# A change to a kernel

A Trainium2 kernel in Tile for eight cores. Each change is traced through the code before it is run; then its result is given, and at the end why.

## The inputs

From the reference program:

~~~python
kernel_name = 'mk_adj_ffn_d1_adj_r2_a5049e'
~~~

The reference program's inputs, by name, type and shape, before any split over the cores:

~~~text
x: bfloat16 [10000, 128]
adj: bfloat16 [10000, 10000]
L0_gnn_item_feat: bfloat16 [10000, 128]
L0_gnn_W_item: bfloat16 [128, 128]
L0_gnn_b_item: bfloat16 [128]
L0_gnn_W_user: bfloat16 [128, 128]
L0_gnn_b_user: bfloat16 [128]
L0_ffn_gate_w: bfloat16 [128, 8]
L0_ffn_gate_b: bfloat16 [8]
L0_ffn_W1: bfloat16 [8, 128, 256]
L0_ffn_b1: bfloat16 [8, 256]
L0_ffn_W2: bfloat16 [8, 256, 128]
L0_ffn_b2: bfloat16 [8, 128]
~~~

## The kernel

This version passes the check below.

~~~python
from concourse import bass, mybir
from concourse.kernels.custom_comms.operand import get_peer_info
from concourse.libnrt import ArmIdentity, PhysicalAddress
BF = mybir.dt.bfloat16
F32 = mybir.dt.float32
U32 = mybir.dt.uint32
ALU = mybir.AluOpType
ACT = mybir.ActivationFunctionType
ET = mybir.EngineType
NBLK = 10
ROWS = 1250
QC = 2500
NB = 40
FS = 320
FO = 32
NCH = 4
CB = NB // NCH
RANKS = list(range(8))
GROUPS = [(0, 4), (4, 7), (7, 9), (9, 10)]
PHYS = {ArmIdentity(k, n=128).logical: k for k in range(128)}
def route(logical):
    return get_peer_info(PhysicalAddress.from_phys(PHYS[logical]), PhysicalAddress.from_phys(PHYS[logical - logical % 8]))
def input_shard_spec():
    ax = ("core_a", "core_b", "hbm")
    return {"x": (ax, None), "adj": (ax, None)}
def kernel(tc, ins, outs):
    nc = tc.nc
    adj, x, feat = ins["adj"], ins["x"], ins["L0_gnn_item_feat"]
    out = outs[0]
    with (
        tc.sbuf_pool(name="const", bufs=1) as cp,
        tc.sbuf_pool(name="tr", bufs=2) as tp,
        tc.sbuf_pool(name="work", bufs=3) as wp,
        tc.sbuf_pool(name="work2", bufs=2) as wp2,
        tc.psum_pool(name="pagg", bufs=2) as pagg,
        tc.psum_pool(name="pmisc", bufs=1) as pm,
        tc.psum_pool(name="ph", bufs=2) as ph,
    ):
        nat = [cp.tile([128, 4, 4, 640], BF, name=f"nat{i}") for i in range(3)]
        F = cp.tile([128, NB, FS], BF, name="F")
        xs = cp.tile([128, NBLK, 128], BF, name="xs")
        w1 = cp.tile([128, 8, 256], BF, name="w1")
        w2 = cp.tile([128, 8, 2, 128], BF, name="w2")
        every = [cp.tile([128, 8, b - a, 128], BF, name=f"every{a}") for a, b in GROUPS]
        def ob(blk):
            i, (a, _) = next((i, g) for i, g in enumerate(GROUPS) if g[0] <= blk < g[1])
            return every[i][:, 0, blk - a, :]
        xnT = cp.tile([128, NBLK, 128], BF, name="xnT")
        mv1 = cp.tile([128, NBLK, 2], F32, name="mv1")
        rs1 = cp.tile([128, NBLK], F32, name="rs1")
        b1 = cp.tile([128, 2, 8], F32, name="b1")
        sa = [cp.tile([128, 131], BF, name=f"sa{i}") for i in range(2)]
        cwp = [cp.tile([128, 128], BF, name=f"cwp{i}") for i in range(2)]
        ys = [pm.tile([128, 4, 128], F32, name=f"y{i}") for i in range(2)]
        y = lambda e: ys[e % 2][:, e // 2 % 4, :]
        bank = lambda name: pm.tile([128, 512], F32, name=name)
        W = lambda name, shape, dt=F32: wp.tile(shape, dt, name=name)
        def load_adj(blk, ch):
            n = nat[blk % 3]
            c0 = ch * CB * 64
            w = min(CB * 64, QC - c0)
            for g in range(4):
                col = g * QC + c0
                if blk < 9:
                    nc.sync.dma_start(
                        out=n[g * 32:g * 32 + 32, ch, :, :w],
                        in_=adj[:1152, col:col + w].rearrange("(r j b) c -> b j r c", j=32, b=9)[blk])
                else:
                    base = adj[1152:, col:col + w]
                    nc.sync.dma_start(
                        out=n[g * 32:g * 32 + 26, ch, :, :w],
                        in_=bass.AP(base.tensor, base.offset, [[10000, 26], [24 * 10000, 4], [1, w]]))
            if blk == 3:
                nc.sync.dma_start(out=w2[:, 2 * ch:2 * ch + 2],
                                  in_=ins["L0_ffn_W2"][2 * ch:2 * ch + 2].rearrange("e (p k) d -> p e k d", k=2))
        def load_feat(ch):
            b0 = ch * CB
            b1_ = min(b0 + CB, NB - 1)
            for g in range(4):
                src = feat[g * QC:(g + 1) * QC, :]
                nc.sync.dma_start(
                    out=F[g * 32:g * 32 + 32, b0:b1_, FO:FO + 256],
                    in_=src[b0 * 64:b1_ * 64, :].rearrange("(b i q) c -> i b (q c)", i=32, q=2))
                if ch == NCH - 1:
                    nc.sync.dma_start(
                        out=F[g * 32:g * 32 + 2, NB - 1, FO:FO + 256],
                        in_=src[39 * 64:, :].rearrange("(i q) c -> i (q c)", q=2))
        def small(name, shape, src):
            t = cp.tile(shape, BF, name=name)
            nc.gpsimd.dma_start(out=t[:], in_=src)
            return t
        Ts, Ps = {}, {}
        def transpose_unit(blk, ch):
            if ch == 0:
                Ts[blk] = tp.tile([128, NB, 4, 32], U32, name="T")
            n = nat[blk % 3][:].bitcast(U32)
            nc.vector.transpose(
                out=Ts[blk][:, ch * CB:(ch + 1) * CB].rearrange("p b r j -> p r b j"),
                in_=n[:, ch, :, :].rearrange("p r (b i) -> p r b i", i=32))
        def stream_unit(blk, b0, n_):
            if b0 == 0:
                Ps[blk] = pagg.tile([128, 512], F32, name="P")
            Tb = Ts[blk][:].rearrange("p b r j -> p b (r j)").bitcast(BF).rearrange("p b (u q) -> p b u q", q=2)
            for b in range(b0, b0 + n_):
                for q in range(2):
                    nc.tensor.matmul(
                        Ps[blk][:, q:q + 129], lhsT=Tb[:, b, :, q], rhs=F[:, b, FO - 1 + q * 129:FO - 1 + q * 129 + 129],
                        start=(b == 0 and q == 0), stop=(b == NB - 1 and q == 1), skip_group_check=True)
        prologue = tc.manual_schedule(engines={ET.PE, ET.DVE, ET.Activation, ET.Pool, ET.SP})
        prologue.__enter__()
        nc.vector.memset(F[:, NB - 1, :], 0.0)
        nc.vector.memset(F[:, :, FO - 1:FO], 1.0)
        nc.vector.memset(F[:, :, FO + 256:FO + 257], 1.0)
        warm = cp.tile([1, 8], F32, name="warm")
        nc.vector.memset(warm[:], 0.0)
        nc.scalar.activation(out=warm[:], in_=warm[:], func=ACT.Gelu)
        wi_n = cp.tile([128, 128], BF, name="wi_n")
        wu_n = cp.tile([128, 128], BF, name="wu_n")
        for ch in range(NCH):
            load_adj(0, ch)
            load_feat(ch)
            if ch == 0:
                nc.sync.dma_start(out=xs[:, :9, :], in_=x[:1152, :].rearrange("(p b) c -> p b c", b=9))
            if ch == 1:
                nc.sync.dma_start(out=wi_n[:], in_=ins["L0_gnn_W_item"][:, :])
                nc.sync.dma_start(out=wu_n[:], in_=ins["L0_gnn_W_user"][:, :])
        ones = cp.tile([128, 128], F32, name="ones")
        nc.vector.memset(ones[:], 1.0)
        nc.vector.memset(xs[:, 9, :], 0.0)
        wi_p = cp.tile([128, 2, 128], BF, name="wi_p")
        nc.vector.memset(wi_p[:], 0.0)
        gb8 = cp.tile([128, 8], BF, name="gb8")
        nc.vector.memset(gb8[:], 0.0)
        b2 = cp.tile([128, 128], BF, name="b2")
        nc.vector.memset(b2[:], 0.0)
        b1n = cp.tile([128, 256], BF, name="b1n")
        nc.vector.memset(b1n[:], 0.0)
        mhalf = cp.tile([128, NBLK], F32, name="mhalf")
        nc.vector.memset(mhalf[:], -0.5)
        nc.gpsimd.memset(nat[0][:, 3, :, QC - 1920:], 0.0)
        ident = cp.tile([128, 128], F32, name="ident")
        nc.gpsimd.affine_select(out=ident[:], in_=ones[:], pattern=[[-1, 128]], base=0,
                                channel_multiplier=1, compare_op=ALU.is_equal, fill=0.0)
        identb = cp.tile([128, 128], BF, name="identb")
        nc.scalar.copy(out=identb[:], in_=ident[:])
        row = lambda e: identb[:, e:e + 1].broadcast_to([128, 128])
        for r in range(4):
            nc.gpsimd.dma_start(out=xs[r * 32:r * 32 + 26, 9, :], in_=x[1152 + r * 24:1152 + r * 24 + 26, :])
        nc.gpsimd.dma_start(out=b1n[0:8, :], in_=ins["L0_ffn_b1"][:, :])
        nc.gpsimd.dma_start(out=wi_p[:, 0, 0:1], in_=ins["L0_gnn_b_item"][:, None])
        nc.gpsimd.dma_start(out=wi_p[:, 1, 126:127], in_=ins["L0_gnn_b_item"][:, None])
        nc.gpsimd.dma_start(out=wi_p[:, 1, 127:128], in_=ins["L0_gnn_b_user"][:, None])
        nc.gpsimd.dma_start(out=gb8[0:1, :], in_=ins["L0_ffn_gate_b"][None, :])
        gw_b = small("gw_b", [128, 8], ins["L0_ffn_gate_w"][:, :])
        nc.gpsimd.dma_start(out=b2[0:8, :], in_=ins["L0_ffn_b2"][:, :])
        for t in sa:
            nc.gpsimd.memset(t[:, 130:131], 1.0)
        for t in cwp:
            nc.gpsimd.memset(t[:], 0.0)
        for i in (1, 2):
            nc.gpsimd.memset(nat[i][:, 3, :, QC - 1920:], 0.0)
        wiT = cp.tile([128, 2, 128], BF, name="wiT")
        wuT = cp.tile([128, 128], BF, name="wuT")
        gw = cp.tile([128, 8], F32, name="gw")
        iota = cp.tile([128, 8], F32, name="iota")
        for ch in range(NCH):
            load_adj(1, ch)
        for ch in range(NCH):
            load_adj(2, ch)
            nc.sync.dma_start(out=w1[:, 2 * ch:2 * ch + 2], in_=ins["L0_ffn_W1"][2 * ch:2 * ch + 2].rearrange("e d h -> d e h"))
        def ln_stats(b0, b1_):
            for blk in range(b0, b1_):
                st = wp.tile([128, 6], F32, name="st1")
                nc.vector.bn_stats(out=st[:], in_=xs[:, blk, :])
                nc.vector.bn_aggr(out=mv1[:, blk, :], in_=st[:])
        def ln_x():
            for blk in range(NBLK):
                nc.vector.tensor_scalar(out=ob(blk), in0=xs[:, blk, :], scalar1=mv1[:, blk, 0:1],
                                        scalar2=rs1[:, blk:blk + 1], op0=ALU.subtract, op1=ALU.mult)
        def ln_xT(b0, b1_):
            ptb = bank("C")[:].bitcast(BF)
            for blk in range(b0, b1_):
                nc.tensor.transpose(ptb[:, (blk - b0) * 128:(blk - b0 + 1) * 128], ob(blk), identb[:])
            nc.scalar.copy(out=xnT[:, b0:b1_, :], in_=ptb[:, :(b1_ - b0) * 128])
        def setup_weights():
            ptb = bank("A")[:].bitcast(BF)
            nc.scalar.copy(out=wi_p[:, 0, 1:128], in_=wi_n[:, 0:127])
            nc.scalar.copy(out=wi_p[:, 1, 125:126], in_=wi_n[:, 127:128])
            for k in range(2):
                nc.tensor.transpose(ptb[:, k * 128:k * 128 + 128], wi_p[:, k, :], identb[:])
            nc.tensor.transpose(ptb[:, 256:384], wu_n[:], identb[:])
            for k in range(2):
                nc.tensor.transpose(ptb[:, 384 + 128 * k:512 + 128 * k], b1nv[:, k, :], identb[:])
            nc.scalar.copy(out=wiT[:].rearrange("p k c -> p (k c)"), in_=ptb[:, 0:256])
            nc.scalar.copy(out=wuT[:], in_=ptb[:, 256:384])
            nc.scalar.copy(out=b1[:], in_=ptb[:, 384:640].rearrange("p (k e) -> p k e", k=2)[:, :, 0:8])
            nc.scalar.mul(out=gb8[:], in_=gb8[:], mul=0.5)
            nc.scalar.mul(out=gw[:], in_=gw_b[:], mul=0.5)
        def rstd_x():
            nc.gpsimd.tensor_scalar(out=rs1[:], in0=mv1[:, :, 1], scalar1=1e-5, scalar2=None, op0=ALU.add)
            nc.gpsimd.tensor_tensor(out=rs1[:], in0=rs1[:], in1=mhalf[:], op=ALU.pow)
            for e in range(8):
                nc.gpsimd.memset(iota[:, e:e + 1], float(e))
        def prologue_step(g):
            if g == 0:
                ln_x()
            if g == 2:
                setup_weights()
            if g in (5, 6, 7):
                ln_xT((g - 5) * 4, min((g - 4) * 4, NBLK))
        b1nv = b1n[:].rearrange("e (p k) -> e k p", k=2)
        transpose_unit(0, 0)
        ln_stats(0, 8)
        transpose_unit(0, 1)
        ln_stats(8, 10)
        rstd_x()
        load_adj(3, 0)
        load_adj(3, 1)
        prologue.__exit__(None, None, None)
        w1v = w1[:].rearrange("d e (p k) -> d e k p", k=2)
        class Post:
            def __init__(self, blk):
                self.blk = blk
            def sums_out(self):
                nc.scalar.copy(out=sa[self.blk % 2][:, 0:130], in_=Ps[self.blk][:, 0:130])
            def sums_T(self):
                ptb = bank("A")[:].bitcast(BF)
                nc.tensor.transpose(ptb[:, 0:128], sa[self.blk % 2][:, 0:128], identb[:])
                nc.tensor.transpose(ptb[:, 128:256], sa[self.blk % 2][:, 3:131], identb[:])
                self.aT = W("aT", [128, 2, 128], BF)
                nc.scalar.copy(out=self.aT[:].rearrange("p k c -> p (k c)"), in_=ptb[:, 0:256])
            def gnn(self):
                self.p2 = bank("A")
                p2 = self.p2[:, 0:128]
                nc.tensor.matmul(p2, lhsT=xnT[:, self.blk, :], rhs=wuT[:], start=True, stop=False)
                for k in range(2):
                    nc.tensor.matmul(p2, lhsT=self.aT[:, k, :], rhs=wiT[:, k, :], start=False, stop=(k == 1))
            def resid(self):
                self.x1 = W("x1", [128, 128])
                nc.vector.scalar_tensor_tensor(out=self.x1[:], in0=self.p2[:, 0:128], scalar=0.0, in1=xs[:, self.blk, :],
                                               op0=ALU.max, op1=ALU.add)
            def stats(self):
                self.st = W("st", [128, 6])
                nc.vector.bn_stats(out=self.st[:], in_=self.x1[:])
            def aggr(self):
                self.mv = W("mv", [128, 2])
                nc.vector.bn_aggr(out=self.mv[:], in_=self.st[:])
            def rstd(self):
                self.rs = W("rs", [128, 1])
                nc.gpsimd.tensor_scalar(out=self.rs[:], in0=self.mv[:, 1:2], scalar1=1e-5, scalar2=None, op0=ALU.add)
                nc.gpsimd.tensor_tensor(out=self.rs[:], in0=self.rs[:], in1=mhalf[:, 0:1], op=ALU.pow)
            def norm(self):
                nm = W("nm", [128, 1])
                nc.gpsimd.tensor_scalar(out=nm[:], in0=self.mv[:, 0:1], scalar1=self.rs[:], scalar2=-1.0, op0=ALU.mult, op1=ALU.mult)
                self.xn = W("xn", [128, 128])
                nc.scalar.activation(out=self.xn[:], in_=self.x1[:], func=ACT.Identity, bias=nm[:], scale=self.rs[:])
            def norm_dve(self):
                self.xn = W("xn", [128, 128])
                nc.vector.tensor_scalar(out=self.xn[:], in0=self.x1[:], scalar1=self.mv[:, 0:1], scalar2=self.rs[:],
                                        op0=ALU.subtract, op1=ALU.mult)
            def norm_T(self, fast=False, at="A"):
                p3 = bank(at)
                nc.tensor.transpose(p3[:, 0:128], self.xn[:], ident[:])
                self.nT = W("nT", [128, 128])
                self.nTb = W("nTb", [128, 128], BF)
                if fast:
                    nc.vector.tensor_copy(out=self.nTb[:], in_=p3[:, 0:128])
                    nc.scalar.copy(out=self.nT[:], in_=p3[:, 0:128])
                else:
                    nc.scalar.copy(out=self.nT[:], in_=p3[:, 0:128])
                    nc.gpsimd.tensor_copy(out=self.nTb[:], in_=self.nT[:])
            def gate(self, at="C"):
                self.p4 = bank(at)
                nc.tensor.matmul(self.p4[:, 0:8], lhsT=row(0), rhs=gb8[:], start=True, stop=False)
                nc.tensor.matmul(self.p4[:, 0:8], lhsT=self.nT[:], rhs=gw[:], start=False, stop=True)
            def top(self):
                self.mx = W("mx", [128, 8])
                nc.vector.max(out=self.mx[:], in_=self.p4[:, 0:8])
            def top_i(self):
                self.ix = W("ix", [128, 8], U32)
                nc.vector.max_index(out=self.ix[:], in_max=self.mx[:], in_values=self.p4[:, 0:8])
            def tanh(self):
                self.th = W("th", [128, 8])
                nc.scalar.activation(out=self.th[:], in_=self.p4[:, 0:8], func=ACT.Tanh, scale=-1.0, bias=self.mx[:, 0:1])
            def mask(self, eng=None):
                eng = eng or nc.gpsimd
                ixf = W("ixf", [128, 2])
                eng.tensor_copy(out=ixf[:], in_=self.ix[:, 0:2])
                m0 = W("m0", [128, 8])
                eng.tensor_scalar(out=m0[:], in0=iota[:], scalar1=ixf[:, 0:1], scalar2=None, op0=ALU.is_equal)
                self.m = W("m1", [128, 8])
                eng.tensor_scalar(out=self.m[:], in0=iota[:], scalar1=ixf[:, 1:2], scalar2=None, op0=ALU.is_equal)
                eng.tensor_add(out=self.m[:], in0=self.m[:], in1=m0[:])
            def den(self):
                self.de = W("de", [128, 8])
                nc.vector.tensor_scalar(out=self.de[:], in0=self.th[:], scalar1=1.0, scalar2=None, op0=ALU.add)
            def den_r(self):
                nc.vector.reciprocal(out=self.de[:], in_=self.de[:])
            def exps(self):
                self.sm = W("sm", [128, 1])
                self.ex = W("ex", [128, 8])
                nc.vector.scalar_tensor_tensor(out=self.ex[:], in0=self.th[:], scalar=1.0, in1=self.de[:],
                                               op0=ALU.subtract, op1=ALU.mult, accum_out=self.sm[:])
            def sum_r(self):
                nc.vector.reciprocal(out=self.sm[:], in_=self.sm[:])
            def weights(self):
                self.cw = W("cw", [128, 8])
                nc.vector.scalar_tensor_tensor(out=self.cw[:], in0=self.ex[:], scalar=self.sm[:], in1=self.m[:],
                                               op0=ALU.mult, op1=ALU.mult)
            def weights_b(self, eng=None):
                (eng or nc.gpsimd).tensor_copy(out=cwp[self.blk % 2][:, 0:8], in_=self.cw[:])
            def weights_T(self, fast=False):
                ptb = bank("C")[:].bitcast(BF)
                nc.tensor.transpose(ptb[:, 0:128], cwp[self.blk % 2][:], identb[:])
                self.cT = W("cT", [128, 128], BF)
                if fast:
                    nc.vector.tensor_copy(out=self.cT[:], in_=ptb[:, 0:128])
                else:
                    nc.scalar.copy(out=self.cT[:], in_=ptb[:, 0:128])
            def bias2(self):
                self.p6 = bank("C")
                nc.tensor.matmul(self.p6[:, 0:128], lhsT=self.cT[:], rhs=b2[:], start=True, stop=True)
            def resid2(self):
                self.w = W("w", [128, 128])
                nc.vector.tensor_add(out=self.w[:], in0=self.p6[:, 0:128], in1=self.x1[:])
            def ffn1(self, e):
                if e == 0:
                    self.h1 = wp2.tile([128, 16, 128], BF, name="h1")
                hp = ph.tile([128, 4, 128], F32, name="hp")
                for k in range(2):
                    nc.tensor.matmul(hp[:, k, :], lhsT=w1v[:, e, k, :], rhs=self.nTb[:], start=True, stop=True)
                for k in range(2):
                    nc.scalar.activation(out=self.h1[:, 2 * e + k, :], in_=hp[:, k, :], func=ACT.Gelu, bias=b1[:, k, e:e + 1])
            def ffn1_bias(self, c4):
                hp = ph.tile([128, 4, 128], F32, name="hp")
                for k in range(4):
                    nc.tensor.matmul(hp[:, k, :], lhsT=b1nv[:, k % 2, :], rhs=row(c4 * 2 + k // 2),
                                     start=(k == 0), stop=False, skip_group_check=True)
                return hp
            def ffn1_pair(self, c4, hp):
                if c4 == 0:
                    self.h1 = wp2.tile([128, 16, 128], BF, name="h1")
                for k in range(4):
                    nc.tensor.matmul(hp[:, k, :], lhsT=w1v[:, c4 * 2 + k // 2, k % 2, :], rhs=self.nTb[:],
                                     start=False, stop=True, skip_group_check=True)
                nc.scalar.activation(out=self.h1[:, c4 * 4:c4 * 4 + 4, :], in_=hp[:], func=ACT.Gelu)
            def ffn2(self, e, y=y):
                for k in range(2):
                    nc.tensor.matmul(y(e), lhsT=self.h1[:, 2 * e + k, :], rhs=w2[:, e, k, :], start=(k == 0), stop=(k == 1))
            def scale(self, e):
                self.z = wp2.tile([128, 128], F32, name=f"z{e % 4}")
                nc.scalar.activation(out=self.z[:], in_=y(e), func=ACT.Identity, scale=self.cw[:, e:e + 1])
                self.zs = getattr(self, "zs", []) + [self.z]
            def add(self, e):
                nc.gpsimd.tensor_add(out=self.zs[e][:], in0=self.zs[e][:], in1=self.zs[e - 1][:])
            def finish(self):
                nc.gpsimd.tensor_add(out=ob(self.blk), in0=self.zs[7][:], in1=self.w[:])
            def acc(self, e, y=y):
                if e == 1:
                    self.v = W("v", [128, 128])
                    nc.vector.tensor_scalar(out=self.v[:], in0=y(e), scalar1=self.cw[:, e:e + 1], scalar2=None, op0=ALU.mult)
                else:
                    t = self.v if e % 2 else self.w
                    nc.vector.scalar_tensor_tensor(out=t[:], in0=y(e), scalar=self.cw[:, e:e + 1], in1=t[:],
                                                   op0=ALU.mult, op1=ALU.add)
                if e == 7:
                    nc.vector.tensor_add(out=ob(self.blk), in0=self.v[:], in1=self.w[:])
            def op(self, o, part):
                if part == 0:
                    if 18 <= o < 26: self.scale(o - 18)
                    if 20 <= o < 27: self.add(o - 19)
                    if o == 27: self.finish()
                if part == 1:
                    if o == 0: self.sums_out()
                    if o == 1: self.sums_T()
                    if o == 2: self.gnn()
                    if o == 3: self.resid()
                    if o == 4: self.stats()
                    if o == 5:
                        self.aggr()
                        self.rstd()
                    if o == 7: self.norm()
                    if o == 8: self.norm_T()
                    if o == 9: self.gate()
                    if o == 10: self.top()
                    if o == 11:
                        self.top_i()
                        self.tanh()
                    if o == 12:
                        self.mask()
                        self.den()
                    if o == 13: self.den_r()
                    if o == 14: self.exps()
                    if o == 15: self.sum_r()
                    if o == 16:
                        self.weights()
                        self.weights_b()
                    if o == 20: self.weights_T()
                    if o == 21: self.bias2()
                    if o == 22: self.resid2()
                if part == 2:
                    if 10 <= o < 18: self.ffn1(o - 10)
                    if 17 <= o < 25: self.ffn2(o - 17)
        def send(i):
            for arm in tc.SwitchCoreId([ET.Pool], n=128):
                r = arm.logical % 8
                if r:
                    to = route(arm.logical)
                    cc.remote_dma(every[i][:, r], every[i][:, 0], remote_sem=cc.sems[i], pid=to.peer_pid,
                                  routing_id=to.peer_routing_id, dma_engine_mask=to.peer_dma_mask)
                else:
                    cc.wait_entry_barrier(synchronizes=[every[i][:, 0]])
        def store(i):
            b0, b1_ = GROUPS[i]
            ranks = out[:, :].rearrange("(r i) c -> r i c", r=8)
            for arm in tc.SwitchCoreId([ET.Pool, ET.SP], n=128):
                if arm.logical % 8 == 0:
                    n = sum(route(arm.logical + q).peer_dma_mask.bit_count() for q in RANKS[1:])
                    cc.wait_inc(cc.sems[i], n, acquire=[every[i][:, 1:]])
                    if b1_ <= 9:
                        nc.sync.dma_start(
                            out=ranks[:, :1152].rearrange("r (p b) c -> p r b c", b=9)[:, :, b0:b1_],
                            in_=every[i][:])
                    else:
                        for g in range(4):
                            n_ = 24 if g < 3 else 26
                            nc.sync.dma_start(
                                out=ranks[:, 1152 + 24 * g:1152 + 24 * g + n_].rearrange("r j c -> j r c"),
                                in_=every[i][g * 32:g * 32 + n_, :, 0, :])
        posts = [Post(b) for b in range(NBLK)]
        with (
            tc.collective(replica_groups=[RANKS], shared_outs=[t[:] for t in every], sems=len(GROUPS)) as cc,
            tc.manual_schedule(engines={ET.PE, ET.DVE, ET.Activation, ET.Pool, ET.SP}),
        ):
            ahead = 1
            for g in range(8 * NBLK):
                k, sl = divmod(g, 8)
                def post(part):
                    for b in range(max(k - 4, 0), k):
                        posts[b].op(g - 8 * (b + 1), part)
                post(0)
                post(2)
                stream_unit(k, sl * 5, 5)
                if g % 2 == 0 or g == 37:
                    while ahead < min(g // 2 + (1 if 8 <= g < 37 else 2), NCH * NBLK - 1):
                        ahead += 1
                        n, ch = divmod(ahead, NCH)
                        transpose_unit(n, ch)
                        if n + 3 < NBLK:
                            load_adj(n + 3, ch)
                if g < 8:
                    prologue_step(g)
                post(1)
                if g == 60:
                    send(0)
                if g == 72:
                    store(0)
            p6, p7, p8, p9 = posts[6:]
            def pair(p, c4):
                p.ffn1_pair(c4, p.ffn1_bias(c4))
            p9.sums_out()
            p9.sums_T()
            p8.norm_T(fast=True, at="C")
            p7.ffn1(6)
            p7.weights()
            p7.weights_b(nc.vector)
            p6.op(24, 0)
            p6.op(24, 2)
            p9.gnn()
            p9.resid()
            p9.stats()
            p9.aggr()
            p9.rstd()
            p8.gate()
            p7.ffn1(7)
            p8.top()
            p8.top_i()
            pair(p8, 0)
            p8.tanh()
            for o in (25, 26, 27):
                p6.op(o, 0)
            p8.mask()
            for e in range(4):
                p7.ffn2(e)
            pair(p8, 1)
            p9.norm_dve()
            for e in range(4, 8):
                p7.ffn2(e)
            for e in range(4):
                p7.scale(e)
                if e:
                    p7.add(e)
            p9.norm_T(fast=True)
            p8.den()
            p8.den_r()
            p8.exps()
            pair(p8, 2)
            p9.gate(at="A")
            p8.sum_r()
            pair(p9, 0)
            p9.top()
            p8.weights()
            p9.top_i()
            p8.weights_b(nc.vector)
            p9.tanh()
            p9.mask()
            p7.weights_T(fast=True)
            p7.bias2()
            p7.resid2()
            pair(p8, 3)
            p9.den()
            for e in range(4, 8):
                p7.scale(e)
                p7.add(e)
            send(1)
            p7.finish()
            pair(p9, 1)
            p8.weights_T(fast=True)
            p8.bias2()
            p9.den_r()
            p8.resid2()
            y8 = [pagg.tile([128, 4, 128], F32, name="P") for _ in range(2)]
            y8 = (lambda t: lambda e: t[e // 4][:, e % 4, :])(y8)
            for e in range(4):
                p8.ffn2(e, y8)
            p9.exps()
            p8.acc(0, y8)
            p8.acc(1, y8)
            p9.sum_r()
            pair(p9, 2)
            p8.acc(2, y8)
            p9.weights()
            p8.acc(3, y8)
            p9.weights_b(nc.vector)
            for e in range(4, 8):
                p8.ffn2(e, y8)
            p9.weights_T(fast=True)
            p9.bias2()
            pair(p9, 3)
            for e in range(4, 8):
                p8.acc(e, y8)
            send(2)
            y9 = [*ys, bank("A")[:].rearrange("p (k c) -> p k c", c=128), ph.tile([128, 4, 128], F32, name="hp")]
            y9 = (lambda t: lambda e: t[e // 2][:, e % 2, :])(y9)
            for e in range(8):
                p9.ffn2(e, y9)
            p9.resid2()
            for e in range(8):
                p9.acc(e, y9)
            send(3)
            for i in (1, 2, 3):
                store(i)
~~~

## The check

Each version is built for the chip and then run in the instruction-level simulator with its race detector on. The run must end, and the outputs must be finite and agree with the reference within bounds. A version can fail by a data race, a semaphore race, a deadlock, NaN or inf, wrong values, a read of memory that it has not written, or a refusal by the build. The simulator fills memory that was never written with NaN and refuses most reads of bytes that still belong to an earlier tile. Tile gives a tile its slot at its first write; tiles of one tag take their slots in the order in which the code first writes them, while other ready work may be reordered; a deadlock over slots is found when the kernel is built. The race detector takes semaphore waits and drains, with what follows from them, as order. Queue order serves between TensorE's matmuls and transposes, except in the row-tile case below; on another engine it does not order a compute instruction's write after an earlier compute instruction's read, whatever the distance. It also counts as data races, when nothing orders them, two engines on one PSUM bank and 32-partition quadrant, reads included; two matmuls from different row tiles of one tiling mode into one bank and quadrant; and two Pool instructions in which different Q7 cores both read or both write the same 16 partitions, the cores being counted from each operand's start partition. A wait on an engine's compute instruction covers its earlier compute instructions. Most reads of SBUF or PSUM bytes last written under another tensor's name are refused, padding included.

## Change 1, to the kernel above

~~~diff
--- before.py
+++ after.py
@@ -344,9 +344,12 @@
                     nc.tensor.matmul(hp[:, k, :], lhsT=w1v[:, c4 * 2 + k // 2, k % 2, :], rhs=self.nTb[:],
                                      start=False, stop=True, skip_group_check=True)
                 nc.scalar.activation(out=self.h1[:, c4 * 4:c4 * 4 + 4, :], in_=hp[:], func=ACT.Gelu)
-            def ffn2(self, e, y=y):
+            def ffn2(self, e, y=y, bias=False):
+                if bias:
+                    nc.tensor.matmul(y(e), lhsT=row(e), rhs=b2[:], start=True, stop=False)
                 for k in range(2):
-                    nc.tensor.matmul(y(e), lhsT=self.h1[:, 2 * e + k, :], rhs=w2[:, e, k, :], start=(k == 0), stop=(k == 1))
+                    nc.tensor.matmul(y(e), lhsT=self.h1[:, 2 * e + k, :], rhs=w2[:, e, k, :],
+                                     start=(k == 0 and not bias), stop=(k == 1))
             def scale(self, e):
                 self.z = wp2.tile([128, 128], F32, name=f"z{e % 4}")
                 nc.scalar.activation(out=self.z[:], in_=y(e), func=ACT.Identity, scale=self.cw[:, e:e + 1])
@@ -360,11 +363,12 @@
                     self.v = W("v", [128, 128])
                     nc.vector.tensor_scalar(out=self.v[:], in0=y(e), scalar1=self.cw[:, e:e + 1], scalar2=None, op0=ALU.mult)
                 else:
-                    t = self.v if e % 2 else self.w
-                    nc.vector.scalar_tensor_tensor(out=t[:], in0=y(e), scalar=self.cw[:, e:e + 1], in1=t[:],
+                    t = self.v if e % 2 else self.acc_to
+                    first = self.acc_from if e == 0 else t
+                    nc.vector.scalar_tensor_tensor(out=t[:], in0=y(e), scalar=self.cw[:, e:e + 1], in1=first[:],
                                                    op0=ALU.mult, op1=ALU.add)
                 if e == 7:
-                    nc.vector.tensor_add(out=ob(self.blk), in0=self.v[:], in1=self.w[:])
+                    nc.vector.tensor_add(out=ob(self.blk), in0=self.v[:], in1=self.acc_to[:])
             def op(self, o, part):
                 if part == 0:
                     if 18 <= o < 26: self.scale(o - 18)
@@ -441,8 +445,8 @@
                 post(0)
                 post(2)
                 stream_unit(k, sl * 5, 5)
-                if g % 2 == 0 or g == 37:
-                    while ahead < min(g // 2 + (1 if 8 <= g < 37 else 2), NCH * NBLK - 1):
+                if g % 2 == 0:
+                    while ahead < min(g // 2 + (1 if g >= 8 else 2), NCH * NBLK - 1):
                         ahead += 1
                         n, ch = divmod(ahead, NCH)
                         transpose_unit(n, ch)
@@ -461,90 +465,92 @@
             p9.sums_out()
             p9.sums_T()
             p8.norm_T(fast=True, at="C")
+            p6.ffn2(7)
             p7.ffn1(6)
+            p6.scale(6)
             p7.weights()
             p7.weights_b(nc.vector)
-            p6.op(24, 0)
-            p6.op(24, 2)
+            p7.ffn1(7)
+            p6.scale(7)
             p9.gnn()
             p9.resid()
             p9.stats()
             p9.aggr()
             p9.rstd()
+            p6.add(5)
+            p6.add(6)
+            p6.add(7)
+            p6.finish()
             p8.gate()
-            p7.ffn1(7)
             p8.top()
             p8.top_i()
             pair(p8, 0)
             p8.tanh()
-            for o in (25, 26, 27):
-                p6.op(o, 0)
-            p8.mask()
+            p8.mask(nc.vector)
             for e in range(4):
                 p7.ffn2(e)
             pair(p8, 1)
             p9.norm_dve()
+            p8.den()
+            p7.scale(0)
+            p7.scale(1)
+            p7.add(1)
+            p9.norm_T(fast=True)
+            p8.den_r()
+            p8.exps()
+            p8.sum_r()
+            p8.weights()
+            p8.weights_b(nc.vector)
+            pair(p8, 2)
+            p9.gate(at="A")
+            pair(p9, 0)
+            p7.scale(2)
+            p7.scale(3)
+            p7.add(2)
+            p7.add(3)
+            p9.top()
+            p9.top_i()
+            p9.tanh()
+            p9.mask(nc.vector)
+            pair(p8, 3)
             for e in range(4, 8):
                 p7.ffn2(e)
-            for e in range(4):
-                p7.scale(e)
-                if e:
-                    p7.add(e)
-            p9.norm_T(fast=True)
-            p8.den()
-            p8.den_r()
-            p8.exps()
-            pair(p8, 2)
-            p9.gate(at="A")
-            p8.sum_r()
-            pair(p9, 0)
-            p9.top()
-            p8.weights()
-            p9.top_i()
-            p8.weights_b(nc.vector)
-            p9.tanh()
-            p9.mask()
-            p7.weights_T(fast=True)
+            p7.weights_T()
+            pair(p9, 1)
+            p9.den()
             p7.bias2()
-            p7.resid2()
-            pair(p8, 3)
-            p9.den()
-            for e in range(4, 8):
-                p7.scale(e)
-                p7.add(e)
-            send(1)
-            p7.finish()
-            pair(p9, 1)
-            p8.weights_T(fast=True)
-            p8.bias2()
-            p9.den_r()
-            p8.resid2()
             y8 = [pagg.tile([128, 4, 128], F32, name="P") for _ in range(2)]
             y8 = (lambda t: lambda e: t[e // 4][:, e % 4, :])(y8)
             for e in range(4):
                 p8.ffn2(e, y8)
+            p7.resid2()
+            p9.den_r()
+            p8.weights_T()
             p9.exps()
-            p8.acc(0, y8)
-            p8.acc(1, y8)
             p9.sum_r()
+            p9.weights()
+            for e in range(4, 8):
+                p7.scale(e)
+                p7.add(e)
+            p7.finish()
+            p8.bias2()
             pair(p9, 2)
-            p8.acc(2, y8)
-            p9.weights()
-            p8.acc(3, y8)
-            p9.weights_b(nc.vector)
             for e in range(4, 8):
                 p8.ffn2(e, y8)
-            p9.weights_T(fast=True)
-            p9.bias2()
+            send(1)
+            p8.resid2()
+            p8.acc_from = p8.acc_to = p8.w
+            for e in range(8):
+                p8.acc(e, y8)
+            y9 = [*ys, bank("A")[:].rearrange("p (k c) -> p k c", c=128), pm.tile([128, 4, 128], F32, name="C")]
+            y9 = (lambda t: lambda e: t[e // 2][:, e % 2, :])(y9)
+            for e in range(4):
+                p9.ffn2(e, y9, bias=True)
             pair(p9, 3)
             for e in range(4, 8):
-                p8.acc(e, y8)
+                p9.ffn2(e, y9, bias=True)
             send(2)
-            y9 = [*ys, bank("A")[:].rearrange("p (k c) -> p k c", c=128), ph.tile([128, 4, 128], F32, name="hp")]
-            y9 = (lambda t: lambda e: t[e // 2][:, e % 2, :])(y9)
-            for e in range(8):
-                p9.ffn2(e, y9)
-            p9.resid2()
+            p9.acc_from, p9.acc_to = p9.x1, W("w", [128, 128])
             for e in range(8):
                 p9.acc(e, y9)
             send(3)
~~~

### Trace

1. The hunks in order.
   - `ffn2` gains `bias`: one extra matmul of `row(e)` and `b2` into `y(e)`.
   - `acc` reads and writes `acc_from`/`acc_to` instead of `w`.
   - The loop loses `g == 37`, and `ahead` uses +1 from g = 8 on. This touches `T`, `nat` and the adj loads.
   - The tail is reordered. It touches tags `h1` (wp2, 2 slots), `hp` (ph, 2), `z0..z3` (wp2, 2), `A`, `C`, `y0`, `y1` (pm, 1 each), `P` (pagg, 2), `w`, `cw` and `cwp`. `mask` moves to VectorE for p8 and p9. `weights_b`, `weights_T`, `bias2` and `resid2` are dropped for p9. `y9` takes tag `C` in place of `hp`.

2. Is the bias matmul right? `row(e)` is column e of the identity broadcast to 128 columns, so out[m, n] = b2[e, n]. With `start=True, stop=False`, followed by k=0 with `start=(k == 0 and not bias)` = False and k=1, all three matmuls add into one group. The groups of one bank run one after another, so a later start clears bits only after the earlier group is finished. Operands are bf16 in SBUF and output is fp32 in PSUM. That is legal and closed.

3. Is p9 complete without `bias2`? `acc(0)` gives w = y0·cw0 + x1, `acc(1)` starts `v`, and `acc(7)` stores v + w. Each y already contains b2[e], so the sum matches the old x1 + Σcw·b2 + Σcw·y. p8 sets `p8.acc_from = p8.acc_to = p8.w` after `p8.resid2()`. p9's new `w` is the fourth of the tail in 3 slots and needs p6.w, released by `p6.finish()` long before. The values hold.

4. Does the loop edit still feed `stream_unit`? Step g reads unit g//2. At even g−2 the bound is (g−2)//2 + 1 = g//2, so that unit has been transposed. At g=8 it needs unit 4, and g=6 reached 3+2 = 5. At g=38 it needs 19, and g=36 reached 19. At g=78 the cap of 39 had already been reached at g=76. The order is kept.

5. Where p6 and p7 stand at the tail: at g=79, p6 has o=23, so `scale(5)`, `add(4)` and `ffn2(6)` are done. The tail does `ffn2(7)`, scales 6 and 7, adds 5 to 7, and `finish`. That is exactly the remainder. p7 has o=15, with `sum_r` and `ffn1(5)` done; `ffn1(6)`, `weights` and `ffn1(7)` follow. No call is missing.

6. Tag `h1`, 2 slots, first written by the Gelu on ScalarE. p6 and p7 hold the two slots on entering the tail. p8's first write is the Gelu of `pair(p8, 0)`; it needs p6.h1, last read by `p6.ffn2(7)`, now earlier on PE. That closes.
   p9's first write is the Gelu of `pair(p9, 0)`. It needs the p7 slot, because p8.h1 is still being filled. Who last reads p7.h1? `p7.ffn2(e)` for e = 4..7. In the old text those stood before `pair(p9, 0)`. In the new text the order is `pair(p9, 0)`, `p7.scale(2)`, `p7.scale(3)`, adds, `p9.top()` … `pair(p8, 3)`, then `for e in range(4, 8): p7.ffn2(e)`.
   So the ScalarE instruction must wait for PE instructions written after it. A forward wait alone is not yet a cycle.

7. Can PE reach `p7.ffn2(4..7)` while ScalarE is held at that Gelu? After `pair(p9, 0)`, PE has `pair(p8, 3)`. Its `hp` slots run p8-1, p8-2, p9-0, p8-3, so p8-3 takes the slot of p8-2, released by the Gelu of `pair(p8, 2)`, ahead of the held one. PE passes that.
   Next is `p7.ffn2(4)` into `y(4)` = `ys[0][:, 2, :]`. `ys[0]` is one 2 KiB bank (4 × 128 fp32). Earlier in the code, `p7.scale(2)` reads `y(2)` = `ys[0][:, 1, :]`, in the same bank and on ScalarE. The columns are disjoint, but Tile serializes a same-bank pair of two engines within one tensor, and the Trainium skill's PSUM page states that different addresses in one bank and quadrant still collide. So `p7.ffn2(4)` waits for `p7.scale(2)`. Likewise `p7.ffn2(5)` into `ys[1]` waits for `p7.scale(3)`.

8. Where are `p7.scale(2)` and `p7.scale(3)` on ScalarE? Both are written after `pair(p9, 0)`, hence behind its Gelu. The block is under `tc.manual_schedule` with `ET.Activation` and `ET.PE` named, so the written order on those engines is taken as the issue order. ScalarE's queue is strict FIFO by the skill's PSUM page. The chain is:
   - Gelu of `pair(p9, 0)` waits for release of p7.h1, so for `p7.ffn2(7)`;
   - `p7.ffn2(7)` stands behind `p7.ffn2(4)` on PE;
   - `p7.ffn2(4)` waits for `p7.scale(2)` on the bank;
   - `p7.scale(2)` stands behind the Gelu.

   The cycle is closed.

9. Could something break it? A third `h1` slot would, but `wp2` has `bufs=2`. Scheduling `p7.scale(2)` and `p7.scale(3)` ahead of the blocked Gelu would, but manual order on Activation stands against that. The body of `manual_schedule` is not printed, which leaves some doubt. `scale(0)` and `scale(1)` are written before the Gelu, so only 2 and 3 are caught, and they suffice.

10. Remaining places.
    - `C`: p8 norm_T, p8 gate, p7 weights_T, p7 bias2, p8 weights_T, p8 bias2, y9. Each is read out before the next first write: `p7.resid2()` precedes `p8.weights_T()`, and `p8.resid2()` precedes `p9.ffn2(6)`.
    - `cw`: p9 reuses p6's slot, freed by `p6.scale(7)`.
    - `z`: p7.z4 takes p6.z4, freed by `p6.add(5)`.
    - VectorE `mask` uses only SBUF operands.
    - PSUM is 2 + 4 + 2 = 8 banks, unchanged.

    These add no fault.

11. Weighing: arithmetic, PSUM flags and unit order hold. The `h1` slot cycle between ScalarE and PE follows from the printed order, is certain if manual order is kept, and is met when the slots are assigned at build, before any value is computed. The forecast is a deadlock over the `h1` slot.

Verdict before the run: it deadlocks (chance of passing: 8 in 100).

### Result

The version deadlocked.

~~~text
concourse.bass_interp.DeadlockException: Deadlock detected!
Tile h1_2722 (needed by I-2727, InstActivation from kernel.py::346) is waiting for a slot of tag 'h1' (without tag= or offset=, a tile's tag is its name) of pool 'work2' (bufs=2); all of that tag's slots are held by h1_2425, h1_2648.
If the tiles on a line above must be live at the same time, raise bufs= for their tag or give some of them another tag.
Core 0, ins I-2729, InstActivation from kernel.py::355 deadlocked waiting for instruction I-2727, InstActivation from kernel.py::346 to start in instruction I-2729
Core 0, ins I-2731, InstActivation from kernel.py::355 deadlocked waiting for instruction I-2729, InstActivation from kernel.py::355 to start in instruction I-2731
Core 0, ins I-2732, InstTensorTensor from kernel.py::358 deadlocked waiting for instruction I-2729, InstActivation from kernel.py::355 to complete in instruction I-2732
Core 0, ins I-2733, InstTensorTensor from kernel.py::358 deadlocked waiting for instruction I-2732, InstTensorTensor from kernel.py::358 to complete in instruction I-2733
Core 0, ins I-2733, InstTensorTensor from kernel.py::358 deadlocked waiting for instruction I-2731, InstActivation from kernel.py::355 to complete in instruction I-2733
Core 0, ins I-2739, InstActivation from kernel.py::284 deadlocked waiting for instruction I-2731, InstActivation from kernel.py::355 to start in instruction I-2739
Core 0, ins I-2756, InstActivation from kernel.py::346 deadlocked waiting for instruction I-2739, InstActivation from kernel.py::284 to start in instruction I-2756
Core 0, ins I-2757, InstMatmult from kernel.py::351 deadlocked waiting for instruction I-2729, InstActivation from kernel.py::355 to complete in instruction I-2757
Core 0, ins I-2758, InstMatmult from kernel.py::351 deadlocked waiting for instruction I-2729, InstActivation from kernel.py::355 to complete in instruction I-2758
Core 0, ins I-2758, InstMatmult from kernel.py::351 deadl
~~~

## Trying a fix

Steps 6 to 8 found this fault. Tile h1_2722 is p9's, needed by Gelu I-2727; h1_2425 and h1_2648 are p7's and p8's. I-2729 and I-2731 are `p7.scale(2)` and `p7.scale(3)`; I-2757 and I-2758 are `p7.ffn2(4)`. `pair(p9, 0)` must follow p7's last `ffn2`.

~~~diff
--- before.py
+++ after.py
@@ -504,5 +504,4 @@
             pair(p8, 2)
             p9.gate(at="A")
-            pair(p9, 0)
             p7.scale(2)
             p7.scale(3)
@@ -516,4 +515,5 @@
             for e in range(4, 8):
                 p7.ffn2(e)
+            pair(p9, 0)
             p7.weights_T()
             pair(p9, 1)
~~~

All readers of p7's `h1` now stand before the Gelu that takes its slot, and `p7.scale(2)` and `p7.scale(3)` no longer stand behind it. The order of `hp` becomes p8-2, p8-3, p9-0, p9-1, each read by its own Gelu before reuse. Tile counts and PSUM banks stay the same. Tags `A`, `C`, `P`, `z` and `cw` show no other forward wait; a hidden race or value fault remains a small risk. Chance of passing: 90 in 100.

The patched version passed the check.

The pass confirms that the reordered tail builds, runs without a reported race and gives values within bounds; it was not run on a chip. The patch cures the fault. It gives up the early place of `pair(p9, 0)`, ahead of `pair(p8, 3)` and `p7.ffn2(4)`. Putting the calls from `p7.scale(2)` to `p7.add(3)` before `pair(p9, 0)` would also break the traced cycle, but no run tested that. So the sentence before the patch, that `pair(p9, 0)` "must follow" p7's last `ffn2`, is too strict: that order is enough, not required.

## Why change 1 failed

Under `manual_schedule`, a slot that is freed by an instruction written later is safe only if that instruction waits for nothing behind the new tile's first write. In this kernel the failure follows from the written order that `manual_schedule` keeps on ScalarE and PE and from Tile's serialization of two engines on one PSUM bank. Before the change, `p7.ffn2` for 4 to 7 stood before both `pair(p9, 0)` and `p7.scale(2)`, so the slot was freed by earlier instructions, and `p7.ffn2(4)` had no `p7.scale(2)` before it to wait for.

On a chip. The build stops while the instructions are being ordered, so no program exists and nothing reaches a chip.

The trace in hindsight. Steps 6 to 8 decided it: slot, shared bank and ScalarE order. Step 9's doubt, that the body of `manual_schedule` "is not printed", is settled for this pair: the message has `p7.scale(2)` waiting for the Gelu to start.

One false step. Step 3 calls p9's new `w` "the fourth of the tail". It is the third written there: `p7.resid2()`, `p8.resid2()`, then `W("w", [128, 128])`, because p6's `resid2` ran at g = 78 inside the loop. Its conclusion stands, since p6, p7 and p8 fill the 3 slots and p9 takes p6's. The trace named no second fault, and the patched version showed none.

To carry over. When calls are reordered under `manual_schedule`, find for each tile that reuses a slot the last use of the old tile. If that use is written later, check whether it is itself queued behind the new tile's first write, or whether it or anything ahead of it in its queue waits, directly or through others, on something queued there. A shared PSUM bank is one source of such a wait.
